# Grouped-query attention with compressive memory, then top-2 routed experts plus shared expert

A Trainium2 kernel in raw Bass, and a series of changes to it. Each change is traced through the code, then its result is given.

The kernel normalizes the token rows into `xn`, projects queries, keys and values, and splits queries and keys into three bfloat16 parts whose pairwise products are stacked along the contraction rows of `q_st` and `k_st`. Attention runs in `STEPS` pipelined steps. In each, the tensor engine makes scores twice, once for the row maxima that the vector engine reduces and once with the negated maxima from `m_parts` as three extra rows; the scalar engine takes the exponentials, and the Pool engine splits the maxima and adds the head outputs into `acc` with `add_o`. Bank 7 of `ps` is shared by `transpose_max` and `transpose_o`, with `finish_o` reading the latter's result. Routed tokens pass through 39 expert tiles, and a last loop adds the shared expert and the gathered expert rows into `acc`. The engines are ordered only by counting semaphores.

## The inputs

The reference program's inputs, by name, type and shape:

~~~text
L0_attn_x: float32 [4, 512, 256]
L0_attn_Wq: float32 [256, 256]
L0_attn_Wk: float32 [64, 256]
L0_attn_Wv: float32 [64, 256]
L0_attn_memory: float32 [64, 64]
L0_attn_memory_norm: float32 [64, 1]
L0_attn_memory_weight: float32 [1]
L0_ffn_router_w: float32 [256, 8]
L0_ffn_w1: float32 [8, 256, 1024]
L0_ffn_w2: float32 [8, 512, 256]
L0_ffn_w_gate: float32 [256, 1024]
L0_ffn_w_up: float32 [256, 1024]
L0_ffn_w_down: float32 [1024, 256]
~~~

## The kernel

This version passes the check below. Parts that the changes do not touch are left out, as marked.

~~~python
from contextlib import ExitStack
import numpy as np
import concourse.bass as bass
from concourse import mybir
F32 = mybir.dt.float32
BF16 = mybir.dt.bfloat16
I32 = mybir.dt.int32
U32 = mybir.dt.uint32
ALU = mybir.AluOpType
ACT = mybir.ActivationFunctionType
X_AXIS = mybir.AxisListType.X
P = 128
def wait(eng, sem, value):
    if isinstance(value, int) and value <= 0:
        return
    eng.wait_ge(sem, value)
def build(nc, x, wqT, wkT, wvT, memory, memory_norm, memory_weight, router_w, w1, w2, w_gate, w_up, w_down, out):
    BATCH, SEQ, D = x.shape
    T = BATCH * SEQ
    NT = T // P
    KD = D // P
    DKV = wkT.shape[1]
    DH = 8
    H = DKV // DH
    G = D // DKV
    ST = SEQ // P
    STEPS = BATCH * H
    E, _, F2 = w1.shape
    F = F2 // 2
    FS = w_gate.shape[1]
    TOPK = 2
    TILES = (T * TOPK + E * (P - 1)) // P
    SLOTS = TILES * P
    SCALE = float(np.float32(1.0 / np.sqrt(np.float32(DH))))
    EPS = 1e-5
    Q_PART = (0, 0, 0, 1, 1, 1, 2, 2, 2)
    K_PART = (0, 1, 2, 0, 1, 2, 0, 1, 2)
    NC = len(Q_PART)
    R = NC * DH
    RM = R + 3
    MEMW = DKV + 1
    assert (D, DKV, H, G, ST, E, F, FS, TILES) == (256, 64, 8, 4, 4, 8, 512, 1024, 39)
    q_stacks = nc.dram_tensor("q_stacks", [G, H, R, T], BF16, kind="Internal").ap()
    k_stacks = nc.dram_tensor("k_stacks", [H, R, T], BF16, kind="Internal").ap()
    slot_x = nc.dram_tensor("slot_x", [SLOTS, D], F32, kind="Internal").ap()
    slot_y = nc.dram_tensor("slot_y", [SLOTS, D], F32, kind="Internal").ap()
    x_rows = x.rearrange("b s d -> (b s) d")
    out_rows = out.rearrange("b s d -> (b s) d")
    with ExitStack() as ctx:
        def sb(name, shape, dt=F32):
            return ctx.enter_context(nc.sbuf_tensor(name, shape, dt))
        def sem(name):
            return ctx.enter_context(nc.semaphore(name))
        ps = ctx.enter_context(nc.psum_tensor("ps", [P, 8, 512], F32))
        acc = sb("acc", [P, NT, D])
        xn = sb("xn", [P, NT, D])
        xnT = sb("xnT", [P, KD, T])
        big = sb("big", [P, 24576])
        att = sb("att", [P, 9216])
        o_sb = sb("o_sb", [P, 2, 512])
        v_all = sb("v_all", [P, NT, DKV])
        v_head = sb("v_head", [P, 2, ST, 32])
        ident = sb("ident", [P, P])
        before = sb("before", [P, P], BF16)
        ones = sb("ones", [P, 512], BF16)
        zeros = sb("zeros", [P, D])
        mem_w = sb("mem_w", [P, 2 * MEMW])
        router = sb("router", [P, KD, E])
        mixw = sb("mixw", [P, 4])
        stats = sb("stats", [P, NT, 6])
        meanvar = sb("meanvar", [P, NT, 2])
        sd = sb("sd", [P, NT])
        rstd = sb("rstd", [P, NT])
        logits = sb("logits", [P, NT, E])
        top = sb("top", [P, NT, 8])
# ... lines 76 to 90 left out
        smax = sb("smax", [P, 2, 16])
        negm = sb("negm", [16, 2, P])
        negr = sb("negr", [16, 2, P])
        m_parts = sb("m_parts", [16, 2, 3, P], BF16)
        rden = sb("rden", [P, 2, 16])
        otmp = sb("otmp", [P, 2, 16, DH])
# ... lines 97 to 176 left out
        negm_ready = sem("negm_ready")
        m_hi = sem("m_hi")
        m_res = sem("m_res")
        m_mid = sem("m_mid")
        m_ready = sem("m_ready")
        scores_ready = sem("scores_ready")
# ... lines 183 to 187 left out
        rden_ready = sem("rden_ready")
        o_ready = sem("o_ready")
        o_added = sem("o_added")
        w12_loaded = sem("w12_loaded")
        ex_loaded = [sem(f"ex_loaded{n}") for n in range(2)]
# ... lines 193 to 213 left out
        NF = FS // P
        def live(j):
            return not isinstance(j, int) or 0 <= j < TILES
        def over_tiles(eng, tile):
            for j in range(4):
                tile(j, j // 2, j % 2)
            with eng.Fori(2, TILES // 2 - 1) as pair:
                for a in range(2):
                    tile(pair * 2 + a, pair, a)
            for j in range(TILES // 2 * 2 - 2, TILES + 2):
                tile(j, j // 2, j % 2)
        NLOOP = STEPS // 4
        @block.sync
        def _(sp):
# ... lines 228 to 242 left out
            sp.dma_start(slot_x.rearrange("(j p) d -> p j d", p=P),
                         zeros[:, :].unsqueeze(1).to_broadcast([P, TILES, D])).then_inc(slots_cleared, 16)
            for n in range(4):
                sp.dma_start(k_st[n][R:RM, :], ones[0:3, :]).then_inc(ones_rows, 16)
            for part, done in ((0, part_hi), (1, part_mid), (2, part_lo)):
                sp.wait_ge(done, 1)
                for c in range(NC):
                    if K_PART[c] == part:
                        sp.dma_start(k_stacks[:, DH * c:DH * (c + 1), :], kc[part][:, :]).then_inc(stacks_written, 16)
            for part, done in ((0, part_hi), (1, part_mid), (2, part_lo)):
                sp.wait_ge(done, 2)
                for c in range(NC):
                    if Q_PART[c] == part:
                        for m in range(KD):
                            sp.dma_start(q_stacks[2 * m:2 * m + 2, :, DH * c:DH * (c + 1), :], qc[part][:, m, :])\
                              .then_inc(stacks_written, 16)
            sp.wait_ge(stacks_written, 16 * NC * (1 + KD))
            def load_stack(b, h, n):
                sp.dma_start(q_st[n][0:R, :, :],
                             q_stacks[:, bass.ds(h, 1), :, bass.ds(b * SEQ, SEQ)].rearrange("g o r t -> r (o g) t"))\
                  .then_inc(stack_loaded[n], 16)
                sp.dma_start(k_st[n][0:R, :],
                             k_stacks[bass.ds(h, 1), :, bass.ds(b * SEQ, SEQ)].rearrange("o r t -> r (o t)"))\
                  .then_inc(stack_loaded[n], 16)
            def m_rows(i, s):
                sp.wait_ge(m_ready, i + 1)
                for c in range(3):
                    sp.dma_start(q_st[s % 4][R + c:R + c + 1, :, :].rearrange("o g s -> o (g s)"),
                                 m_parts[0:16, s % 2, c, :]).then_inc(m_loaded[s % 2], 16)
            for n in range(3):
                load_stack(0, n, n)
            if True:
                def steps(b, h0, last):
                    for s in range(4):
                        i = b * H + (h0 + s)
                        m_rows(i, s)
                        if last and s > 0:
                            continue
                        wait(sp, scores_ready, i * 16)
                        if h0 == 4 and s > 0:
                            load_stack(b + 1, s - 1, (s + 3) % 4)
                        else:
                            load_stack(b, h0 + s + 3, (s + 3) % 4)
# ... lines 286 to 291 left out
                steps(BATCH - 1, 4, True)
            sp.wait_ge(pv_done, ST * STEPS)
            sp.dma_start(wg_sb, w_gate.rearrange("(k p) n -> p k n", p=P)).then_inc(shw_loaded, 16)
            sp.dma_start(wu_sb, w_up.rearrange("(k p) n -> p k n", p=P)).then_inc(shw_loaded, 16)
            sp.dma_start(wd_sb, w_down.rearrange("(k p) n -> p k n", p=P)).then_inc(shw_loaded, 16)
            sp.wait_ge(scattered, 16 * TOPK * NT)
            sp.wait_ge(oT_in_psum, STEPS)
            def load_x(j, a):
                wait(sp, exT_in_psum, j - 1)
                sp.dma_start(e_x[:, a, :], slot_x[bass.ds(j * P, P), :]).then_inc(ex_loaded[a], 16)
            def store_y(j, a):
                sp.wait_ge(y_ready, j + 1)
                sp.dma_start(slot_y[bass.ds(j * P, P), :], e_y[:, a, :]).then_inc(y_stored[a], 16)
            def tile(j, pair, a):
                if live(j + 2):
                    load_x(j + 2, a)
                if live(j - 2):
                    store_y(j - 2, a)
# ... lines 310 to 318 left out
        def _(pool):
            count = [0]
            def link(ins):
                count[0] += 1
                ins.then_inc(pool_step, 1)
                pool.wait_ge(pool_step, count[0])
            pool.memset(ident[:, :], 0.0).then_inc(ident_zero, 1)
            pool.wait_ge(ident_zero, 1)
            pool.affine_select(out=ident[:, :], in_=ident[:, :], compare_op=ALU.not_equal, fill=1.0,
                               base=0, pattern=[[-1, P]], channel_multiplier=1).then_inc(ident_ready, 1)
            pool.memset(mem_w[:, :], 0.0).then_inc(mem_zero, 1)
            pool.memset(zeros[:, :], 0.0)
            pool.memset(v_head[:, :, :, :], 0.0)
            link(pool.memset(ones[:, :], 1.0))
            pool.memset(v_head[:, :, :, DH:DH + 1], 1.0)
            pool.iota(iota_e[:, :], pattern=[[1, E]], base=0, channel_multiplier=0,
                      allow_small_or_imprecise_dtypes=True)
            pool.iota(iota_t[:, :], pattern=[[1, TILES]], base=0, channel_multiplier=0,
                      allow_small_or_imprecise_dtypes=True)
            pool.iota(full_at[:, :], pattern=[[P, NT]], base=0, channel_multiplier=0,
                      allow_small_or_imprecise_dtypes=True)
            pool.affine_select(out=before[:, :], in_=ones[:, 0:P], compare_op=ALU.is_gt, fill=0.0,
                               base=0, pattern=[[1, P]], channel_multiplier=-1).then_inc(consts_ready, 1)
            pool.wait_ge(routed, 1)
            pool.wait_ge(slots_cleared, 16)
            for k in range(TOPK):
                for c in range(NT):
                    n = k * NT + c
                    pool.indirect_dma_start(
                        out=slot_x, out_offset=bass.IndirectOffsetOnAxis(ap=slot[:, n:n + 1], axis=0),
                        in_=xn[:, c, :], in_offset=None).then_inc(scattered, 16)
            pool.wait_ge(v_copied, 1)
            def stage_v(i, b, h, s):
                wait(pool, pv_done, ST * (i - 1))
                pool.tensor_copy(v_head[:, s % 2, :, 0:DH],
                                 v_all[:, bass.ds(b * ST, ST), bass.ds(h * DH, DH)]).then_inc(v_head_ready, 1)
            def split_m(i, s, pairs):
                a = s % 2
                pool.wait_ge(negm_ready, i + 1)
                wait(pool, m_loaded[a], pairs * 48)
                pool.tensor_tensor(m_parts[:, a, 0, :], negm[:, a, :], zeros[0:16, 0:P], ALU.subtract).then_inc(m_hi, 1)
                pool.wait_ge(m_hi, i + 1)
                pool.tensor_tensor(negr[:, a, :], negm[:, a, :], m_parts[:, a, 0, :], ALU.subtract).then_inc(m_res, 1)
                pool.wait_ge(m_res, i + 1)
                pool.tensor_tensor(m_parts[:, a, 1, :], negr[:, a, :], zeros[0:16, 0:P], ALU.subtract).then_inc(m_mid, 1)
                pool.wait_ge(m_mid, i + 1)
                pool.tensor_tensor(m_parts[:, a, 2, :], negr[:, a, :], m_parts[:, a, 1, :], ALU.subtract)\
                    .then_inc(m_ready, 1)
            def add_o(i, b, h, s):
                pool.wait_ge(o_ready, i + 1)
                place = acc[:, bass.ds(b * ST, ST), :].rearrange("p t (g c) -> p t g c", g=G)[
                    :, :, :, bass.ds(h * DH, DH)]
                pool.tensor_tensor(place, place, otmp[:, s % 2, :, :].rearrange("p (t g) d -> p t g d", t=ST),
                                   ALU.add).then_inc(o_added, 1)
            pool.wait_ge(mem_used, NT)
            def steps(blk, b, h0, first=False):
                for s in range(4):
                    i = blk * 4 + s
                    stage_v(i, b, h0 + s, s)
                    split_m(i, s, blk * 2 + s // 2)
                    if first and s < 2:
                        continue
                    if s >= 2:
                        add_o(i - 2, b, h0 + s - 2, s)
                    elif h0 == 4:
                        add_o(i - 2, b, h0 + s - 2, s)
                    else:
                        add_o(i - 2, b - 1, H + s - 2, s)
            steps(0, 0, 0, first=True)
            steps(1, 0, 4)
            with pool.Fori(1, BATCH) as b:
                steps(b * 2, b, 0)
                steps(b * 2 + 1, b, 4)
            add_o(STEPS - 2, BATCH - 1, H - 2, 0)
            add_o(STEPS - 1, BATCH - 1, H - 1, 1)
            for a in range(2):
                pool.wait_ge(y_stored[a], 16 * ((TILES + 1 - a) // 2))
# ... lines 396 to 406 left out
        def _(act):
            act.wait_ge(var_ready, 1)
            act.activation(sd[:, :], meanvar[:, :, 1], ACT.Sqrt).then_inc(sd_ready, 1)
            for n in range(0, 8, 2):
                act.wait_ge(xT_in_psum, n + 1)
# ... lines 412 to 431 left out
            def negate_max(i, s):
                act.wait_ge(maxT_in_psum, i + 1)
                wait(act, m_ready, i - 1)
                act.activation(negm[:, s % 2, :], ps[0:16, 7, 0:P], ACT.Copy, scale=-1.0).then_inc(negm_ready, 1)
            def evacuate_o(i, s):
                act.wait_ge(pv_done, ST * (i + 1))
                wait(act, oT_in_psum, i - 1)
                act.activation(o_sb[:, s % 2, :], ps[:, 6, :], ACT.Copy).then_inc(o_copied, 1)
            def exps(i, s, last=False):
                for u in range(16):
                    t, g = divmod(u, G)
                    if u == 2 and not (isinstance(i, int) and i == 0):
                        evacuate_o(i - 1, s + 1)
                    if u == 4 and not last:
                        negate_max(i + 1, s + 1)
                    act.wait_ge(scores_ready, i * 16 + (u + 1))
                    if g == 0:
                        wait(act, pv_done, i * ST + (t - 1))
                    act.activation(probs[:, t % 2, g, :], ps[:, 4 + u % 2, :], ACT.Exp, scale=SCALE)\
                       .then_inc(probs_ready, 1)
# ... lines 452 to 461 left out
            with act.Fori(1, NLOOP - 1) as blk:
                for s in range(4):
                    exps(blk * 4 + s, s)
            for i in range(STEPS - 4, STEPS):
                exps(i, i % 4, last=i == STEPS - 1)
            evacuate_o(STEPS - 1, 1)
            act.wait_ge(scattered, 16 * TOPK * NT)
            def copy_xT(j, a):
                act.wait_ge(exT_in_psum, j + 1)
                wait(act, up_done, (j - 1) * 2)
                act.activation(e_xT[:, a, :, :], ps[:, 4, 0:D].rearrange("p (k n) -> p k n", k=KD), ACT.Copy)\
                   .then_inc(exT_ready, 1)
            def silu_g(j, a):
                act.wait_ge(up_done, j * 2 + 1)
                wait(act, h_ready, j - 1)
                act.activation(e_silu[:, a, :], ps[:, 2 * a, :], ACT.Silu).then_inc(silu_done, 1)
            def copy_y(j, pair, a):
                act.wait_ge(y_in_psum, j + 1)
                wait(act, y_stored[a], pair * 16)
                act.activation(e_y[:, a, :], ps[:, 6 + a, 0:D], ACT.Copy).then_inc(y_ready, 1)
            def tile(j, pair, a):
                if live(j):
                    silu_g(j, a)
                if live(j + 1):
                    copy_xT(j + 1, 1 - a)
                if live(j - 2):
                    copy_y(j - 2, pair - 1, a)
            copy_xT(0, 0)
            over_tiles(act, tile)
            with act.Fori(0, NT // 4) as n:
                for f in range(NF):
                    act.wait_ge(s_up, n * (2 * NF) + (2 * f + 1))
                    act.wait_ge(s_h, n * NF + max(f - 1, 0))
                    act.activation(sh_silu[:, f % 2, :], ps[:, f % 2, :], ACT.Silu).then_inc(s_silu, 1)
        @block.vector
        def _(dve):
            count = [0]
            def link(ins):
                count[0] += 1
                ins.then_inc(dve_step, 1)
                dve.wait_ge(dve_step, count[0])
            for c in range(NT):
                if c % 4 == 0:
                    dve.wait_ge(x_loaded[c // 4], 16)
                last = dve.bn_stats(stats[:, c, :], acc[:, c, :])
            link(last)
            for c in range(NT):
                last = dve.bn_aggr(meanvar[:, c, :], stats[:, c, :])
            link(last)
            dve.tensor_scalar_add(meanvar[:, :, 1], meanvar[:, :, 1], EPS).then_inc(var_ready, 1)
            dve.wait_ge(sd_ready, 1)
            link(dve.reciprocal(rstd[:, :], sd[:, :]))
            link(dve.tensor_tensor(sd[:, :], rstd[:, :], rstd[:, :], ALU.mult))
            link(dve.tensor_tensor(sd[:, :], sd[:, :], meanvar[:, :, 1], ALU.mult))
            link(dve.tensor_scalar(sd[:, :], sd[:, :], -0.5, 1.5, ALU.mult, ALU.add))
            link(dve.tensor_tensor(rstd[:, :], rstd[:, :], sd[:, :], ALU.mult))
            for c in range(NT):
                dve.tensor_scalar(xn[:, c, :], acc[:, c, :], meanvar[:, c, 0:1], rstd[:, c:c + 1],
                                  ALU.subtract, ALU.mult).then_inc(xn_ready, 1)
            for n in range(1, 8, 2):
                dve.wait_ge(xT_in_psum, n + 1)
                dve.tensor_copy(xnT[:, n % 2, 512 * (n // 2):512 * (n // 2 + 1)], ps[:, n, :]).then_inc(xT_odd, 1)
            for u in range(12):
                dve.wait_ge(qk_in_psum, u + 1)
                bank = 3 + u % 4
                if u < 4:
                    ins = dve.tensor_copy(kf[:, 512 * u:512 * (u + 1)], ps[0:DKV, bank, :])
                else:
                    m, n = divmod(u - 4, 4)
                    ins = dve.tensor_copy(qf[:, m, 512 * n:512 * (n + 1)], ps[:, bank, :])
                ins.then_inc(qk_copied, 1)
            dve.wait_ge(logits_in_psum, 1)
            link(dve.tensor_copy(logits[:, :, :], ps[:, 0, 0:NT * E].rearrange("p (c e) -> p c e", c=NT)))
            for c in range(NT):
                last = dve.max(top[:, c, :], logits[:, c, :])
            link(last)
            for c in range(NT):
                last = dve.max_index(topi[:, c, :], top[:, c, :], logits[:, c, :])
            link(last)
            dve.tensor_tensor(score[:, 1, :], top[:, :, 1], top[:, :, 0], ALU.subtract).then_inc(gap_ready, 1)
            link(dve.tensor_copy(choice[:, :, :], topi[:, :, 0:TOPK].rearrange("p c k -> p k c")))
            dve.wait_ge(consts_ready, 1)
            W = TOPK * NT
            dve.tensor_tensor(onehot[:, :, :],
                              choice[:, :, :].rearrange("p k c -> p (k c)").unsqueeze(2).to_broadcast([P, W, E]),
                              iota_e[:, :].unsqueeze(1).to_broadcast([P, W, E]), ALU.is_equal)\
               .then_inc(onehot_ready, 1)
            def parts(f, r, c, n):
                dve.wait_ge(part_hi, n)
                dve.tensor_tensor(r, f, c[0], ALU.subtract).then_inc(residual, 1)
                dve.wait_ge(part_mid, n)
                dve.wait_ge(residual, n)
                dve.tensor_tensor(c[2], r, c[1], ALU.subtract).then_inc(part_lo, 1)
            parts(kf, kr, kc, 1)
            parts(qf, qr, qc, 2)
# ... lines 557 to 563 left out
            while step < W:
                dve.tensor_copy(dst[:, 0:step, :], src[:, 0:step, :])
                link(dve.tensor_tensor(dst[:, step:W, :], src[:, step:W, :], src[:, 0:W - step, :], ALU.add))
                src, dst, other = dst, other, dst
                step *= 2
            link(dve.tensor_tensor(gt[:, :, :], src[:, W - 1, :].unsqueeze(2).to_broadcast([P, E, NT]),
                                   full_at[:, :].unsqueeze(1).to_broadcast([P, E, NT]), ALU.is_gt))
            link(dve.tensor_reduce(tiles_e[:, :], gt[:, :, :], X_AXIS, ALU.add))
            csrc, cdst, cother = tiles_e, cum_a, cum_b
            step = 1
            while step < E:
                dve.tensor_copy(cdst[:, 0:step], csrc[:, 0:step])
                link(dve.tensor_tensor(cdst[:, step:E], csrc[:, step:E], csrc[:, 0:E - step], ALU.add))
                csrc, cdst, cother = cdst, cother, cdst
                step *= 2
            link(dve.tensor_tensor(le[:, :, :], csrc[:, :].unsqueeze(1).to_broadcast([P, TILES, E]),
                                   iota_t[:, :].unsqueeze(2).to_broadcast([P, TILES, E]), ALU.is_le))
            link(dve.tensor_reduce(expert_f[:, :], le[:, :, :], X_AXIS, ALU.add))
            dve.tensor_scalar_min(expert[:, :], expert_f[:, :], float(E - 1))
            link(dve.tensor_tensor(cdst[:, :], csrc[:, :], tiles_e[:, :], ALU.subtract))
            link(dve.tensor_tensor(dst[:, :, :], src[:, :, :], total[:, :, :], ALU.subtract))
            link(dve.tensor_tensor(rank[:, :, :], rank[:, :, :], dst[:, :, :], ALU.add))
            link(dve.scalar_tensor_tensor(dst[:, :, :], cdst[:, :].unsqueeze(1).to_broadcast([P, W, E]), float(P),
                                          rank[:, :, :], ALU.mult, ALU.add))
            link(dve.tensor_tensor(rank[:, :, :], dst[:, :, :], onehot[:, :, :], ALU.mult))
            link(dve.tensor_reduce(slot_f[:, :], rank[:, :, :], X_AXIS, ALU.add))
            dve.tensor_copy(slot[:, :], slot_f[:, :]).then_inc(routed, 1)
            dve.wait_ge(gap_exp, 1)
            link(dve.tensor_scalar_add(score[:, 0, :], score[:, 1, :], 1.0))
            link(dve.reciprocal(score[:, 0, :], score[:, 0, :]))
            dve.tensor_tensor(score[:, 1, :], score[:, 1, :], score[:, 0, :], ALU.mult)
            dve.wait_ge(mix_exp, 1)
            link(dve.tensor_scalar_add(mixw[:, 2:3], mixw[:, 1:2], 1.0))
            link(dve.reciprocal(mixw[:, 2:3], mixw[:, 2:3]))
            link(dve.tensor_scalar(mixw[:, 3:4], mixw[:, 2:3], -1.0, 1.0, ALU.mult, ALU.add))
            dve.wait_ge(q_elu_parts, 2)
            dve.scalar_tensor_tensor(qf, qr, 1.0, qf, ALU.subtract, ALU.add).then_inc(sigma_ready, 1)
            for c in range(NT):
                dve.wait_ge(mem_in_psum, c + 1)
                read = ps[:, 3 + c % 4, 0:G * MEMW].rearrange("p (g n) -> p g n", g=G)
                link(dve.reciprocal(mden[:, c % 2, :], read[:, :, DKV]))
                link(dve.scalar_tensor_tensor(
                    mtmp[:, c % 2, :].rearrange("p (g n) -> p g n", g=G), read[:, :, 0:DKV], mixw[:, 2:3],
                    mden[:, c % 2, :].unsqueeze(2).to_broadcast([P, G, DKV]), ALU.mult, ALU.mult))
                dve.tensor_tensor(acc[:, c, :], acc[:, c, :], mtmp[:, c % 2, :], ALU.add).then_inc(mem_used, 1)
            def maxima(i, s, pair):
                dve.wait_ge(a_ready, i * 8 + (pair + 1))
                if pair == 0:
                    wait(dve, maxT_in_psum, i - 1)
                b = 2 * (pair % 2)
                dve.reduce_max(smax[:, s % 2, 2 * pair:2 * pair + 2], ps[:, b:b + 2, :], X_AXIS).then_inc(max_done, 1)
            def finish_o(i, s):
                a = s % 2
                dve.wait_ge(oT_in_psum, i + 1)
                wait(dve, o_added, i - 1)
                o = ps[:, 7, :].rearrange("p (w n) -> p w n", n=32)
                dve.reciprocal(rden[:, a, :], o[:, :, DH]).then_inc(rden_ready, 1)
                dve.wait_ge(rden_ready, i + 1)
                dve.scalar_tensor_tensor(otmp[:, a, :, :], o[:, :, 0:DH], mixw[:, 3:4],
                                         rden[:, a, :].unsqueeze(2).to_broadcast([P, 16, DH]), ALU.mult, ALU.mult)\
                   .then_inc(o_ready, 1)
            def step(i, s, first=False, ahead=True):
                for pair in range(8):
                    if pair == 4 and not first:
                        finish_o(i - 1, s + 1)
                    if ahead:
                        maxima(i + 2, s, pair)
            for i in range(2):
                for pair in range(8):
                    maxima(i, i, pair)
            for i in range(4):
                step(i, i, first=i == 0)
            with dve.Fori(1, NLOOP - 1) as blk:
                for s in range(4):
                    step(blk * 4 + s, s)
            for i in range(STEPS - 4, STEPS):
                step(i, i % 4, ahead=i + 2 < STEPS)
            finish_o(STEPS - 1, STEPS - 1)
            def copy_hT(j, a):
                dve.wait_ge(hT_in_psum, j + 1)
                wait(dve, y_in_psum, j - 1)
                dve.tensor_copy(e_hT[:, a, :, :].rearrange("p k n -> p (k n)"), ps[:, 5, :]).then_inc(hT_ready, 1)
            def make_h(j, a):
                dve.wait_ge(silu_done, j + 1)
                dve.wait_ge(up_done, j * 2 + 2)
                wait(dve, hT_in_psum, j - 1)
                dve.tensor_tensor(e_h[:, a, :], e_silu[:, a, :], ps[:, 2 * a + 1, :], ALU.mult).then_inc(h_ready, 1)
            def tile(j, pair, a):
                if live(j - 1):
                    copy_hT(j - 1, 1 - a)
                if live(j):
                    make_h(j, a)
            over_tiles(dve, tile)
            dve.wait_ge(y_in_psum, TILES)
            dve.wait_ge(o_added, STEPS)
            with dve.Fori(0, NT // 4) as n:
                for f in range(NF):
                    dve.wait_ge(s_silu, n * NF + (f + 1))
                    dve.wait_ge(s_up, n * (2 * NF) + (2 * f + 2))
                    dve.wait_ge(s_hused, n * NF + max(f - 1, 0))
                    dve.tensor_tensor(sh_h[:, f % 2, :], sh_silu[:, f % 2, :], ps[:, 2 + f % 2, :], ALU.mult)\
                       .then_inc(s_h, 1)
                dve.wait_ge(s_hused, n * NF + NF)
                for c in range(4):
                    row = acc[:, bass.ds(n * 4 + c, 1), :].rearrange("p o d -> p (o d)")
                    dve.tensor_tensor(row, row, ps[:, 4 + c, 0:D], ALU.add).then_inc(s_add, 1)
                dve.wait_ge(gathered, n * (16 * 8) + 16 * 8)
                for k in range(TOPK):
                    for c in range(4):
                        row = acc[:, bass.ds(n * 4 + c, 1), :].rearrange("p o d -> p (o d)")
                        if k == 0:
                            dve.wait_ge(s_add, n * 4 + (c + 1))
                        else:
                            dve.wait_ge(s_mix, n * 8 + (c + 1))
                        dve.scalar_tensor_tensor(row, gath[:, 2 * c + k, :], score[:, k, bass.ds(n * 4 + c, 1)], row,
                                                 ALU.mult, ALU.add).then_inc(s_mix, 1)
        @block.tensor
        def _(pe):
            pe.wait_ge(ident_ready, 1)
            for n in range(8):
                m, g = n % 2, n // 2
                pe.wait_ge(xn_ready, 4 * g + 4)
                for c in range(4):
                    last = pe.transpose(ps[:, n, P * c:P * (c + 1)], xn[:, 4 * g + c, P * m:P * (m + 1)], ident[:, :])
                last.then_inc(xT_in_psum, 1)
            pe.wait_ge(proj_loaded, 64)
            pe.wait_ge(xT_even, 4)
# ... lines 691 to 701 left out
            for u in range(12):
                wait(pe, qk_copied, u - 3)
                for k in range(KD):
                    if u < 4:
# ... lines 706 to 713 left out
            W = TOPK * NT
            flags = onehot[:, :, :].rearrange("p w e -> p (w e)")
            pe.matmul(ps[:, 7, 0:W * E], before[:, :], flags, start=True, stop=True)
            pe.matmul(ps[:, 7, W * E:2 * W * E], ones[:, 0:P], flags, start=True, stop=True)\
              .then_inc(ranks_in_psum, 1)
            pe.wait_ge(mem_loaded, 64)
            pe.wait_ge(sigma_ready, 1)
            for c in range(NT):
                wait(pe, mem_used, c - 3)
                for m in range(KD):
                    last = pe.matmul(ps[:, 3 + c % 4, 2 * MEMW * m:2 * MEMW * (m + 1)], qf[:, m, P * c:P * (c + 1)],
                                     mem_w[:, :], start=True, stop=True)
                last.then_inc(mem_in_psum, 1)
            pe.wait_ge(mem_used, NT)
            pe.wait_ge(v_copied, 1)
            pe.wait_ge(routed, 1)
            pe.wait_ge(ones_rows, 64)
            def scores_for_max(i, s, blk, u):
                pair = u // 2
                if u == 0:
                    pe.wait_ge(stack_loaded[s], blk * 32 + 32)
                if u % 2 == 0:
                    wait(pe, max_done, i * 8 + (pair - 1))
                g, st = divmod(u, ST)
                ins = pe.matmul(ps[:, 2 * (pair % 2) + u % 2, :], q_st[s][0:R, g, P * st:P * (st + 1)],
                                k_st[s][0:R, :], start=True, stop=True)
                if u % 2:
                    ins.then_inc(a_ready, 1)
            def transpose_max(i, s):
                pe.wait_ge(max_done, i * 8 + 8)
                wait(pe, o_ready, i - 2)
                wait(pe, negm_ready, i)
                pe.transpose(ps[0:16, 7, 0:P], smax[:, s % 2, :], ident[:, :]).then_inc(maxT_in_psum, 1)
            def transpose_o(i, s):
                pe.wait_ge(o_copied, i + 1)
                wait(pe, o_ready, i)
                if ahead_of(i):
                    pe.wait_ge(negm_ready, i + 3)
                for st in range(ST):
                    last = pe.transpose(ps[:, 7, P * st:P * (st + 1)], o_sb[:, s % 2, P * st:P * (st + 1)], ident[:, :])
                last.then_inc(oT_in_psum, 1)
            def ahead_of(i):
                return not isinstance(i, int) or i + 2 < STEPS
            def weighted_values(i, s, t):
                pe.wait_ge(probs_ready, i * 16 + 4 * (t + 1))
                if t == 0:
                    pe.wait_ge(v_head_ready, i + 1)
                    wait(pe, o_copied, i)
                for g in range(G):
                    last = pe.matmul(ps[32 * g:32 * (g + 1), 6, :], v_head[:, s % 2, t, :], probs[:, t % 2, g, :],
                                     start=t == 0, stop=t == ST - 1)
                last.then_inc(pv_done, 1)
            def step(i, s, blk, first=False, ahead=True, last=False):
                pe.wait_ge(m_loaded[s % 2], blk * 96 + 48 * (s // 2 + 1))
                for t in range(ST):
                    for g in range(G):
                        u = G * t + g
                        wait(pe, probs_ready, i * 16 + (u - 1))
                        ins = pe.matmul(ps[:, 4 + u % 2, :], k_st[s][0:RM, P * t:P * (t + 1)], q_st[s][0:RM, g, :],
                                        start=True, stop=True)
                        ins.then_inc(scores_ready, 1)
                        if u == 0 and not last:
                            transpose_max(i + 1, s + 1)
                        if ahead:
                            scores_for_max(i + 2, (s + 2) % 4, blk + (s + 2) // 4, u)
                    if t == 1 and not first:
                        transpose_o(i - 1, s + 1)
                    if t >= 1:
# ... lines 782 to 789 left out
            with pe.Fori(1, NLOOP - 1) as blk:
                for s in range(4):
                    step(blk * 4 + s, s, blk)
            for i in range(STEPS - 4, STEPS):
                step(i, i % 4, NLOOP - 1, ahead=i + 2 < STEPS, last=i == STEPS - 1)
            transpose_o(STEPS - 1, STEPS - 1)
            pe.wait_ge(o_ready, STEPS)
            pe.wait_ge(w12_loaded, 16 * 4)
            def transpose_x(j, pair, a):
                pe.wait_ge(ex_loaded[a], pair * 16 + 16)
                wait(pe, exT_ready, j)
                for k in range(KD):
                    last = pe.transpose(ps[:, 4, P * k:P * (k + 1)], e_x[:, a, P * k:P * (k + 1)], ident[:, :])
                last.then_inc(exT_in_psum, 1)
            def up(j, a):
                e = pe.value_load(expert[0:1, bass.ds(j, 1)], min_val=0, max_val=E - 1)
                pe.wait_ge(exT_ready, j + 1)
                wait(pe, h_ready, j - 1)
                for n in range(2):
                    for k in range(KD):
                        w = w1_sb[:, bass.ds(e, 1), k, F * n:F * (n + 1)].rearrange("p o n -> p (o n)")
                        last = pe.matmul(ps[:, 2 * a + n, :], e_xT[:, a, k, :], w, start=k == 0, stop=k == KD - 1)
                    last.then_inc(up_done, 1)
            def transpose_h(j, a):
                pe.wait_ge(h_ready, j + 1)
                wait(pe, hT_ready, j)
                for k in range(F // P):
                    last = pe.transpose(ps[:, 5, P * k:P * (k + 1)], e_h[:, a, P * k:P * (k + 1)], ident[:, :])
                last.then_inc(hT_in_psum, 1)
            def down(j, a):
                e = pe.value_load(expert[0:1, bass.ds(j, 1)], min_val=0, max_val=E - 1)
                pe.wait_ge(hT_ready, j + 1)
                wait(pe, y_ready, j - 1)
                for k in range(F // P):
                    w = w2_sb[:, bass.ds(e, 1), k, :].rearrange("p o n -> p (o n)")
                    last = pe.matmul(ps[:, 6 + a, 0:D], e_hT[:, a, k, :], w, start=k == 0, stop=k == F // P - 1)
                last.then_inc(y_in_psum, 1)
            def tile(j, pair, a):
                if live(j):
                    up(j, a)
                if live(j - 1):
                    transpose_h(j - 1, 1 - a)
                if live(j + 1):
                    transpose_x(j + 1, pair + a, 1 - a)
                if live(j - 2):
                    down(j - 2, a)
# ... lines 836 to 840 left out
                def shared_down(f):
                    pe.wait_ge(s_h, n * NF + (f + 1))
                    if f == 0:
                        pe.wait_ge(s_add, n * 4)
                    for c in range(4):
                        last = pe.matmul(ps[:, 4 + c, 0:D], sh_h[:, f % 2, P * c:P * (c + 1)], wd_sb[:, f, :],
                                         start=f == 0, stop=f == NF - 1)
                    last.then_inc(s_hused, 1)
# ... lines 849 to 858 left out
def kernel(L0_attn_x, L0_attn_Wq, L0_attn_Wk, L0_attn_Wv, L0_attn_memory, L0_attn_memory_norm, L0_attn_memory_weight,
# ... lines 860 to 870 left out
    args = [nc.dram_tensor(name, a.shape, mybir.dt.from_np(a.dtype), kind="ExternalInput").ap()
            for name, a in arrays.items()]
    out = nc.dram_tensor("out", arrays["x"].shape, F32, kind="ExternalOutput").ap()
# ... lines 874 to 877 left out
~~~

## The check

Each version is built for the chip and then run in the instruction-level simulator with its race detector on. The run must end, and the outputs must be finite and agree with the reference within bounds. A version can fail by a data race (a PSUM bank conflict among them), a semaphore race, a deadlock, NaN or inf, wrong values, a read of memory that it has not written, or a refusal by the build. The simulator fills memory that was never written with NaN and refuses most reads of bytes that still belong to an earlier tile.

## Change 1, to the kernel above

~~~diff
--- before.py
+++ after.py
@@ -33,8 +33,8 @@
     SLOTS = TILES * P
     SCALE = float(np.float32(1.0 / np.sqrt(np.float32(DH))))
     EPS = 1e-5
-    Q_PART = (0, 0, 0, 1, 1, 1, 2, 2, 2)
-    K_PART = (0, 1, 2, 0, 1, 2, 0, 1, 2)
+    Q_PART = (0, 0, 1, 1, 0, 2)
+    K_PART = (0, 1, 0, 1, 2, 0)
     NC = len(Q_PART)
     R = NC * DH
     RM = R + 3
@@ -360,7 +360,7 @@
                 pool.wait_ge(m_hi, i + 1)
                 pool.tensor_tensor(negr[:, a, :], negm[:, a, :], m_parts[:, a, 0, :], ALU.subtract).then_inc(m_res, 1)
                 pool.wait_ge(m_res, i + 1)
-                pool.tensor_tensor(m_parts[:, a, 1, :], negr[:, a, :], zeros[0:16, 0:P], ALU.subtract).then_inc(m_mid, 1)
+                pool.tensor_copy(m_parts[:, a, 1, :], negr[:, a, :]).then_inc(m_mid, 1)
                 pool.wait_ge(m_mid, i + 1)
                 pool.tensor_tensor(m_parts[:, a, 2, :], negr[:, a, :], m_parts[:, a, 1, :], ALU.subtract)\
                     .then_inc(m_ready, 1)
@@ -511,10 +511,6 @@
             dve.tensor_scalar_add(meanvar[:, :, 1], meanvar[:, :, 1], EPS).then_inc(var_ready, 1)
             dve.wait_ge(sd_ready, 1)
             link(dve.reciprocal(rstd[:, :], sd[:, :]))
-            link(dve.tensor_tensor(sd[:, :], rstd[:, :], rstd[:, :], ALU.mult))
-            link(dve.tensor_tensor(sd[:, :], sd[:, :], meanvar[:, :, 1], ALU.mult))
-            link(dve.tensor_scalar(sd[:, :], sd[:, :], -0.5, 1.5, ALU.mult, ALU.add))
-            link(dve.tensor_tensor(rstd[:, :], rstd[:, :], sd[:, :], ALU.mult))
             for c in range(NT):
                 dve.tensor_scalar(xn[:, c, :], acc[:, c, :], meanvar[:, c, 0:1], rstd[:, c:c + 1],
                                   ALU.subtract, ALU.mult).then_inc(xn_ready, 1)
~~~

The change cuts the query/key part products from nine to six, makes the middle part of `m_parts` with `tensor_copy`, and drops the four refinement instructions on `rstd`. Two things are to be checked: whether the split in `split_m` still carries `negm` to the needed precision, and whether the unrefined `rstd` and the six products keep the routing and the scores within bounds.

In `split_m`, `pool.tensor_copy(m_parts[:, a, 1, :], negr[:, a, :])` follows `pool.wait_ge(m_res, i + 1)` and increments `m_mid`, which the next line waits for. It rounds float32 `negr` to bfloat16, and the third part subtracts the middle part as stored. Three parts of eight significant bits cover 24. An error left in the shift cancels, because column `DH` of `v_head` is 1.0 and sums the same `probs` into the denominator.

`rstd` is the reciprocal of `sd`, and its `link` holds back the `tensor_scalar` readers. trn2's table square root measures within 58 units in the last place on [1, 2), about 7e-6. That factor is common to a token row, so products linear in the row keep their order.

The six products pair parts (0,0), (0,1), (1,0), (1,1), (0,2) and (2,0). The largest dropped one is at most about 2^-25 of a product, below float32 rounding. `NC` = 6 issues 6 key and 12 query DMAs; 18 x 16 = 288 equals `16 * NC * (1 + KD)`, and all 48 stack rows are written.

Verdict: it passes the check.

Result: the version passed the check.

## Change 2, to the kernel above

~~~diff
--- before.py
+++ after.py
@@ -655,7 +655,6 @@
                     make_h(j, a)
             over_tiles(dve, tile)
             dve.wait_ge(y_in_psum, TILES)
-            dve.wait_ge(o_added, STEPS)
             with dve.Fori(0, NT // 4) as n:
                 for f in range(NF):
                     dve.wait_ge(s_silu, n * NF + (f + 1))
~~~

The change removes the vector engine's wait for `o_added` to reach `STEPS` before the shared-expert loop. Two things are to be checked: whether the `acc` rows of the last two `add_o` calls are ordered before that loop's updates of them by `gathered` or another semaphore, and whether the loop's first pass, which updates `acc` before waiting on `gathered`, touches only rows whose `add_o` calls are already ordered.

`add_o` signals its addition into `acc` through `o_added`. `TILES` = 39 with `ST` = 4 fixes `T` = 2048, so `STEPS` = 32. Calls 30 and 31 have `b` = 3 and update rows `b * ST` = 12 to 15. The vector engine's highest wait on `o_added` is now in `finish_o(31)`: `wait(dve, o_added, i - 1)`, for 30, which covers calls 0 to 29. `gathered` counts DMA completions, 8 of 16 per trip. The Trainium skill's page "GPSIMD Engine Reference" states that a Pool instruction's completion gates what waits on its own semaphore and does not hold back the next Pool instruction, so a DMA issued behind `add_o` does not vouch for it.

In trip `n` = 0 the updates ahead of the `gathered` wait take rows 0 to 3. Those belong to `b` = 0, calls 0 to 7, which are covered.

Trip `n` = 3 starts at `n * 4 + c` = 12. There `dve.tensor_tensor(row, row, ps[:, 4 + c, 0:D], ALU.add)` reads row 12, in which call 30 writes columns 48 to 55 of each 64. Nothing orders that read after that write, and one of the two additions can be lost.

Verdict: it fails with a data race.

Result: the version failed with a data race.

~~~text
RaceCondition: Single-core race (core 0)
READ(acc) without proper synchronization with prior op WRITE(acc) which is Pool instruction #239, but this READ is only synchronized with Pool instructions through #238.
Prior Instruction I-947 :  PL TensorTensor wait:S[o_ready]>=31 out=[dt.float32@acc_set+3120:[[4096, 128], [64, 16], [1, 8]]] in=[dt.float32@acc_set+3120:[[4096, 128], [64, 16], [1, 8]], dt.float32@otmp_set:[[256, 128], [1, 128]]] op=AluOpType.add  update:S[o_added]++1
Current Instruction I-2773 : DVE TensorTensor out=[dt.float32@acc_set:R[DVE_tmp_2780][[4096, 128], [1, 256]]] in=[dt.float32@acc_set:R[DVE_tmp_2780][[4096, 128], [1, 256]], dt.float32@ps_set+2048:[[4096, 128], [1, 256]]] op=AluOpType.add  update:S[s_add]++1
~~~

## Change 3, to the kernel above

~~~diff
--- before.py
+++ after.py
@@ -356,7 +356,7 @@
                 a = s % 2
                 pool.wait_ge(negm_ready, i + 1)
                 wait(pool, m_loaded[a], pairs * 48)
-                pool.tensor_tensor(m_parts[:, a, 0, :], negm[:, a, :], zeros[0:16, 0:P], ALU.subtract).then_inc(m_hi, 1)
+                pool.tensor_copy(m_parts[:, a, 0, :], negm[:, a, :]).then_inc(m_hi, 1)
                 pool.wait_ge(m_hi, i + 1)
                 pool.tensor_tensor(negr[:, a, :], negm[:, a, :], m_parts[:, a, 0, :], ALU.subtract).then_inc(m_res, 1)
                 pool.wait_ge(m_res, i + 1)
~~~

The change makes the first part of `m_parts` with a `tensor_copy` of `negm` in place of subtracting `zeros` from it. Two things are to be checked: whether `tensor_copy` from `negm` into bfloat16 `m_parts` gives a leading part whose residual in `negr` the other two parts can carry, and whether `m_hi` still orders that write before the subtraction that reads it.

`negm` is float32 and `m_parts` is bfloat16, so `pool.tensor_copy(m_parts[:, a, 0, :], negm[:, a, :])` stores `negm` rounded to eight significant bits, the value that subtracting 0.0 stored. `negr` is then `negm` minus the part as stored, so the copy's rounding falls into the residual, within about 2^-8 of `negm`. The other two parts carry eight more bits each, 24 in all. What is left over is common to a query row and cancels: column `DH` of `v_head` is 1.0, so the denominator sums the same `probs`.

The copy keeps `.then_inc(m_hi, 1)`, one increment a step, and `pool.wait_ge(m_hi, i + 1)` still stands before the subtraction. Its input is ordered by `pool.wait_ge(negm_ready, i + 1)`. The slot `a` was last read by the three DMAs of step `i - 2`; `pairs` equals `i // 2`, and `wait(pool, m_loaded[a], pairs * 48)` covers them at 3 x 16 a step. `negate_max(i)` waits for `m_ready` at `i - 1`, so `negm` is not overwritten while `split_m(i - 2)` reads it.

Verdict: it passes the check.

Result: the version passed the check.

## Change 4, to the kernel above

~~~diff
--- before.py
+++ after.py
@@ -511,10 +511,6 @@
             dve.tensor_scalar_add(meanvar[:, :, 1], meanvar[:, :, 1], EPS).then_inc(var_ready, 1)
             dve.wait_ge(sd_ready, 1)
             link(dve.reciprocal(rstd[:, :], sd[:, :]))
-            link(dve.tensor_tensor(sd[:, :], rstd[:, :], rstd[:, :], ALU.mult))
-            link(dve.tensor_tensor(sd[:, :], sd[:, :], meanvar[:, :, 1], ALU.mult))
-            link(dve.tensor_scalar(sd[:, :], sd[:, :], -0.5, 1.5, ALU.mult, ALU.add))
-            link(dve.tensor_tensor(rstd[:, :], rstd[:, :], sd[:, :], ALU.mult))
             for c in range(NT):
                 dve.tensor_scalar(xn[:, c, :], acc[:, c, :], meanvar[:, c, 0:1], rstd[:, c:c + 1],
                                   ALU.subtract, ALU.mult).then_inc(xn_ready, 1)
~~~

The change removes the four vector instructions that refine `rstd` after the reciprocal of `sd`. Two things are to be checked: whether `rstd` from the `Sqrt` activation and `reciprocal` alone is accurate enough for `xn`, the routing and the outputs, and whether the remaining `link` on the reciprocal still orders `rstd` before the `tensor_scalar` instructions that read it.

`sd` receives `ACT.Sqrt` of `meanvar[:, :, 1]`, which already includes `EPS`, and `rstd` is its reciprocal. The four removed lines were one Newton step, `rstd` times 1.5 minus half of `rstd` squared times the variance, whose fixed point is that same inverse root. The table's own error remains: the Trainium skill's page "ScalarE: Activation LUTs" gives 58 units in the last place as the largest measured for `sqrt` on [1, 2), about 7e-6. `rstd[:, c:c + 1]` is one factor for all 256 values of a token, so products linear in that row scale together and keep their order. A score, built from one query and one key row, moves by up to about 1.4e-5 of itself.

`link(dve.reciprocal(rstd[:, :], sd[:, :]))` attaches an increment of `dve_step` to the reciprocal and then waits for that count, and the increment fires on completion. All 16 `tensor_scalar` readers follow that wait. `link` takes its wait value from `count[0]`, which each call raises by one, so dropping four calls lowers increments and waits together.

Verdict: it passes the check.

Result: the version passed the check.
